# A change to a kernel

A Trainium2 kernel in raw Bass. Each change is traced through the code before it is run; then its result is given, and at the end why.

## The inputs

From the reference program:

~~~python
kernel_name = 'mk_flamingo_gated_d1_seqx_r4_9ecc74'
~~~

The reference program's inputs, by name, type and shape:

~~~text
x: float32 [16, 128, 512]
ctx_2048: float32 [16, 128, 512]
g_xattn: float32 [1]
g_ffn: float32 [1]
L0_xattn_Wq: float32 [128, 128]
L0_xattn_bq: float32 [128]
L0_xattn_Wk: float32 [128, 128]
L0_xattn_bk: float32 [128]
L0_xattn_Wv: float32 [128, 128]
L0_xattn_bv: float32 [128]
L0_xattn_Wo: float32 [128, 128]
L0_xattn_bo: float32 [128]
L0_ffn_gate_up_packed: int32 [2816, 64]
L0_ffn_gate_up_scales: float16 [4, 2816]
L0_ffn_down_packed: int32 [512, 176]
L0_ffn_down_scales: float16 [11, 512]
~~~

## The kernel

This version passes the check below. Parts that the changes do not touch are left out, as marked.

~~~python
from contextlib import ExitStack
import numpy as np
import concourse.bass as bass
from concourse import mybir
ALU = mybir.AluOpType
ACT = mybir.ActivationFunctionType
AXIS_X = mybir.AxisListType.X
F32 = mybir.dt.float32
F32R = mybir.dt.float32r
BF16 = mybir.dt.bfloat16
F16 = mybir.dt.float16
FP8E3 = mybir.dt.float8e3
U32 = mybir.dt.uint32
P = 128
B = 16
T = 512
HEADS = 8
KC = P // HEADS
ROT = KC // 2
KT = T // P
INNER = 1408
IT = INNER // P
GU = 2 * INNER // P
LN_EPS = 1e-5
RMS_EPS = 1e-6
# ... lines 26 to 32 stand in the diff
    with ExitStack() as ctx:
        sb = lambda name, shape, dt: ctx.enter_context(nc.sbuf_tensor(name, shape, dt))
        ps = lambda name, shape, dt: ctx.enter_context(nc.psum_tensor(name, shape, dt))
        sem = lambda name: ctx.enter_context(nc.semaphore(name))
        gu_words, dn_words = GU * T // 8, KT * INNER // 8
        words = gu_words + dn_words
        packed = sb("packed", [P, words], U32)
        part_a = sb("part_a", [P, words], U32)
        part_b = sb("part_b", [P, words], U32)
        sign = sb("sign", [P, words], U32)
        gu_vals = sb("gu_vals", [P, GU, 2, T // 2], BF16)
        dn_vals = sb("dn_vals", [P, KT, 2, INNER // 2], BF16)
        gu_sc16 = sb("gu_sc16", [KT * GU, P], F16)
# ... lines 46 to 66 left out
        with nc.Block() as block:
            @block.sync
            def _(sp):
# ... lines 70 to 75 left out
                sp.dma_start(keep["ident"][:], d["ident"]).then_inc(ident_in, 16)
            @block.vector
            def _(dve):
# ... lines 79 to 91 left out
                def scale_tile(buf, vals, scales, groups):
                    for odd in range(2):
                        out = buf[:, 0:groups * P].rearrange("p (g c two) -> p g c two", g=groups, two=2)[:, :, :, odd]
                        last = nc.vector.tensor_tensor(
                            out, vals[odd].rearrange("p (g c) -> p g c", g=groups),
                            scales.unsqueeze(2).to_broadcast([P, groups, P // 2]), ALU.mult)
                    last.then_inc(scaled, 1)
                def rest_tile(rest, head, tile_ps):
                    nc.vector.tensor_tensor(rest, tile_ps, head.bitcast(F32), ALU.subtract).then_inc(rests, 1)
                dve.wait_ge(vals_ok, 4)
                with dve.Fori(0, GU // 2) as i:
                    for p in range(2):
                        t = i * 2 + p
                        scale_tile(wtile[p], [gu_vals[:, bass.ds(t, 1), o, :].rearrange("p a c -> p (a c)") for o in range(2)],
                                   gu_sc[:, :, bass.ds(t, 1)].rearrange("p g a -> p (g a)"), KT)
                        dve.wait_ge(heads, t + 1)
                        rest_tile(keep["gu_rest"][:, :, bass.ds(t * P, P)], keep["gu_head"][:, :, bass.ds(t * P, P)],
                                  wt_ps[p][:])
                for n, (t, g0, groups) in enumerate(chunks):
                    p, at = n % 2, GU + n
                    scale_tile(wtile[p], [dn_vals[:, t, o, g0 * 64:(g0 + groups) * 64] for o in range(2)],
                               dn_sc[:, g0:g0 + groups, t], groups)
                    dve.wait_ge(heads, at + 1)
                    rest_tile(keep["dn_rest"][:, g0:g0 + groups, t * P:(t + 1) * P],
                              keep["dn_head"][:, g0:g0 + groups, t * P:(t + 1) * P], wt_ps[p][:, 0:groups, :])
            @block.scalar
            def _(act):
# ... lines 119 to 124 left out
                for odd, part, need in ((0, part_a, 4), (1, part_b, 6)):
                    act.wait_ge(bits, need)
                    by = part[:].bitcast(FP8E3)
                    nc.scalar.activation(gu_vals[:, :, odd, :], by[:, 0:4 * gu_words].rearrange("p (t c) -> p t c", t=GU),
                                         ACT.Copy).then_inc(vals_ok, 1)
                    nc.scalar.activation(dn_vals[:, :, odd, :], by[:, 4 * gu_words:].rearrange("p (t c) -> p t c", t=KT),
                                         ACT.Copy).then_inc(vals_ok, 1)
                with act.Fori(0, GU // 2) as i:
                    for p in range(2):
                        t = i * 2 + p
                        act.wait_ge(turned, t + 1)
                        nc.scalar.activation(keep["gu_head"][:, :, bass.ds(t * P, P)], wt_ps[p][:], ACT.Copy).then_inc(heads, 1)
                for n, (t, g0, groups) in enumerate(chunks):
                    act.wait_ge(turned, GU + n + 1)
                    nc.scalar.activation(keep["dn_head"][:, g0:g0 + groups, t * P:(t + 1) * P],
                                         wt_ps[n % 2][:, 0:groups, :], ACT.Copy).then_inc(heads, 1)
            @block.tensor
            def _(pe):
                pe.wait_ge(ident_in, 16)
                pe.wait_ge(scales_f32, 2)
                nc.tensor.transpose(sc_ps[:, 0:KT * GU], gu_sc32[:], keep["ident"][0:KT * GU, 0:KT * GU]).then_inc(scales_t, 1)
                nc.tensor.transpose(sc_ps[:, KT * GU:], dn_sc32[:], keep["ident"][0:IT * KT, 0:IT * KT]).then_inc(scales_t, 1)
                def turn(p, groups):
                    for k in range(groups):
                        last = nc.tensor.transpose(wt_ps[p][:, k, :], wtile[p][:, k * P:(k + 1) * P], keep["ident"][:])
                    last.then_inc(turned, 1)
                with pe.Fori(0, GU // 2) as i:
# ... lines 152 to 157 left out
def project(nc, d, keep):
    with ExitStack() as ctx:
        sb = lambda name, shape, dt: ctx.enter_context(nc.sbuf_tensor(name, shape, dt))
        ps = lambda name, shape, dt: ctx.enter_context(nc.psum_tensor(name, shape, dt))
        sem = lambda name: ctx.enter_context(nc.semaphore(name))
        wq, wk, wv = (sb(n, [P, P], F32) for n in ("wq", "wk", "wv"))
        bias_q, bias_qs, bias_k = (sb(n, [P, 1], F32) for n in ("bias_q", "bias_qs", "bias_k"))
        bias_v = sb("bias_v", [P, P], F32)
        eps = sb("ln_eps", [P, 1], F32)
        cos, sin = sb("cos", [P, T], F32), sb("sin", [P, T], F32)
        two = range(2)
        xt = [sb(f"xt{p}", [P, T], F32) for p in two]
        ct = [sb(f"ct{p}", [P, T], F32) for p in two]
        xn = [sb(f"xn{p}", [P, T], F32) for p in two]
        stats = [sb(f"stats{p}", [P, 6], F32) for p in two]
        moments = [sb(f"moments{p}", [P, 2], F32) for p in two]
        rstd = [sb(f"rstd{p}", [P, 2], F32) for p in two]
        proj = [sb(f"proj{p}", [P, 2, T], F32) for p in two]
# ... lines 176 to 182 stand in the diff
        const_in = sem("const_in")
        loaded = [sem(f"loaded{p}") for p in two]
        stored = [sem(f"stored{p}") for p in two]
        consts = sem("consts")
        stat = sem("stat")
        dev = sem("dev")
        inv = sem("inv")
        normed = sem("normed")
        projected = sem("projected")
        biased = sem("biased")
        swapped = sem("swapped")
        cosine = sem("cosine")
        rotated = sem("rotated")
# ... lines 196 to 198 left out
        v_ready = sem("v_ready")
        partner = [(i // KC) * KC + ((i % KC + ROT // 2) % ROT if i % KC < ROT else i % KC) for i in range(32)]
        with nc.Block() as block:
            @block.sync
            def _(sp):
                for out, name in ((wq, "wqT"), (wk, "wkT"), (wv, "wvT"), (cos, "cos"), (sin, "sin")):
                    sp.dma_start(out[:], d[name]).then_inc(const_in, 16)
                sp.dma_start(bias_q[:], d["bq"].rearrange("(p a) -> p a", a=1)).then_inc(const_in, 16)
                sp.dma_start(bias_k[:], d["bk"].rearrange("(p a) -> p a", a=1)).then_inc(const_in, 16)
                sp.dma_start(bias_v[:], d["bv"].rearrange("(a n) -> a n", a=1).to_broadcast([P, P])).then_inc(const_in, 16)
                def load(b, p):
                    sp.dma_start(xt[p][:], d["x"][bass.ds(b, 1)].rearrange("a p t -> (a p) t")).then_inc(loaded[p], 16)
                    sp.dma_start(ct[p][:], d["ctx"][bass.ds(b, 1)].rearrange("a p t -> (a p) t")).then_inc(loaded[p], 16)
# ... lines 212 to 218 stand in the diff
                    for p in two:
                        b = i * 2 + p
                        sp.wait_ge(projected, b + 1)
                        load(b + 2, p)
                        sp.wait_ge(rests, 2 * b + 2)
                        sp.wait_ge(v_ready, b + 1)
                        store(b, p)
                for p in two:
                    b = B - 2 + p
                    sp.wait_ge(rests, 2 * b + 2)
                    sp.wait_ge(v_ready, b + 1)
                    store(b, p)
                for p in two:
                    sp.wait_ge(stored[p], 32 * (B // 2))
            def vector_step(dve, i, p, first):
# ... lines 234 to 237 left out
                dve.sem_inc(passed, 1)
# ... lines 239 to 241 left out
                dve.wait_ge(inv, b + 1)
                nc.vector.tensor_scalar(xn[p][:], xt[p][:], moments[p][:, 0:1], rstd[p][:, 1:2], ALU.subtract,
                                        ALU.mult).then_inc(normed, 1)
            def vector_rotate(dve, i, p, first):
                b = i * 2 + p
                for w in two:
                    dve.wait_ge(biased, b * 2 + w + 1)
                    if not first:
                        dve.wait_ge(rests, b * 2 - 4 + w + 1)
                    dve.sem_inc(passed, 1)
                    nc.vector.stream_shuffle(swap[p][:, w], proj[p][:, w], partner).then_inc(swapped, 1)
                    dve.wait_ge(swapped, b * 4 + 2 * w + 1)
                    nc.vector.tensor_tensor(swap[p][:, w], swap[p][:, w], sin[:], ALU.mult).then_inc(swapped, 1)
# ... lines 255 to 263 stand in the diff
                    nc.vector.tensor_tensor(swap[p][:, w], swap[p][:, w], by_cos[p][:, w], ALU.add).then_inc(rotated, 1)
            @block.vector
            def _(dve):
# ... lines 267 to 272 stand in the diff
                vector_step(dve, 1, 0, False)
                vector_rotate(dve, 0, 1, True)
                vector_step(dve, 1, 1, False)
                with dve.Fori(1, B // 2 - 1) as i:
                    for p in two:
                        vector_rotate(dve, i, p, False)
                        vector_step(dve, i + 1, p, False)
                for p in two:
                    vector_rotate(dve, B // 2 - 1, p, False)
            def scalar_dev(act, i, p):
                b = i * 2 + p
                act.wait_ge(stat, b * 2 + 2)
                nc.scalar.activation(rstd[p][:, 0:1], moments[p][:, 1:2], ACT.Sqrt, bias=eps[:]).then_inc(dev, 1)
            def scalar_split(act, i, p, first):
                b = i * 2 + p
                act.wait_ge(projected, b + 1)
                if not first:
# ... lines 290 to 292 left out
                for w in two:
                    act.wait_ge(rotated, b * 2 + w + 1)
                    if not first:
                        act.wait_ge(stored[p], i * 32)
                    nc.scalar.activation(split[p][:, w, 0], swap[p][:, w], ACT.Copy).then_inc(heads, 1)
            @block.scalar
            def _(act):
                act.wait_ge(consts, 2)
# ... lines 301 to 306 left out
                with act.Fori(1, B // 2 - 1) as i:
# ... lines 308 to 310 left out
                for p in two:
                    scalar_split(act, B // 2 - 1, p, False)
            def pool_step(pool, i, p, first):
                b = i * 2 + p
                for w in two:
                    pool.wait_ge(biased, b * 2 + w + 1)
                    nc.gpsimd.tensor_tensor(by_cos[p][:, w], proj[p][:, w], cos[:], ALU.mult).then_inc(cosine, 1)
                for w in two:
                    pool.wait_ge(heads, b * 2 + w + 1)
                    if not first:
                        pool.wait_ge(stored[p], i * 32)
# ... lines 322 to 324 left out
            def _(pool):
# ... lines 326 to 328 left out
                with pool.Fori(1, B // 2) as i:
                    for p in two:
                        pool_step(pool, i, p, False)
            def tensor_step(pe, i, p, first):
# ... lines 333 to 335 left out
                if not first:
                    pe.wait_ge(biased, b * 2 - 2)
                    pe.wait_ge(v_ready, b - 1)
                nc.tensor.matmul(q_ps[p][:], wq[:], xn[p][:], start=True, stop=True)
                nc.tensor.matmul(k_ps[p][:], wk[:], ct[p][:], start=True, stop=True)
                for k in range(KT):
                    last = nc.tensor.matmul(v_ps[p][:, k * P:(k + 1) * P], ct[p][:, k * P:(k + 1) * P], wv[:],
                                            start=True, stop=True)
                last.then_inc(projected, 1)
            @block.tensor
            def _(pe):
# ... lines 347 to 349 left out
                with pe.Fori(1, B // 2) as i:
                    for p in two:
                        tensor_step(pe, i, p, False)
UNITS = 4
SCORE_UNITS = 3
TILES = HEADS * KT
HALF_LOADS = 2 * 2 * PARTS
def score_tiles(unit, slot):
    if unit >= SCORE_UNITS:
        return []
    n, slots = unit * QUAD + slot, SCORE_UNITS * QUAD
    return [(t // KT, t % KT, t) for t in range(TILES * n // slots, TILES * (n + 1) // slots)]
def attend(nc, d, keep):
    with ExitStack() as ctx:
        sb = lambda name, shape, dt: ctx.enter_context(nc.sbuf_tensor(name, shape, dt))
# ... lines 365 to 379 stand in the diff
        attn = sb("attn", [P, T], F32)
        wo = [sb(f"wo{q}", [P, P], F32) for q in two]
        bias_o, gate_bias = sb("bias_o", [P, 1], F32), sb("gate_bias", [P, 1], F32)
        gate_in = sb("gate_in", [P, 2], F32)
        st_ps = [ps(f"st_ps{p}", [P, 2, T], F32) for p in two]
        s_ps = [ps(f"s_ps{p}", [P, T], F32) for p in two]
        pv_ps = ps("pv_ps", [P, T], F32)
        misc_ps = ps("misc_ps", [P, T], F32)
        const_in = sem("const2_in")
# ... lines 389 to 396 stand in the diff
        max_neg = sem("max_neg")
        max_in = [sem(f"max_in{p}") for p in two]
        st_done = sem("st_done")
        expd = sem("expd")
# ... lines 401 to 407 stand in the diff
        quad_done = sem("quad_done")
        mixed = sem("mixed")
        attn_ok = sem("attn_ok")
# ... lines 411 to 417 stand in the diff
                for stack, which, parts in ((q_stack, 0, (0, 0, 1)), (k_stack, 1, (0, 1, 0))):
                    for odd in two:
                        for c, part in enumerate(parts):
# ... lines 421 to 456 stand in the diff
                for q in two:
                    for j in range(QUAD):
                        rows = slice((q * QUAD + j) * KC, (q * QUAD + j + 1) * KC)
                        sp.dma_start(wo[q][2 * KC * j:2 * KC * j + KC, :], d["woT"][rows, :]).then_inc(const_in, 16)
                sp.dma_start(bias_o[:], d["bo"].rearrange("(p a) -> p a", a=1)).then_inc(const_in, 16)
                sp.dma_start(gate_in[:, 0:1], d["g_xattn"].rearrange("(a n) -> a n", a=1).to_broadcast([P, 1])).then_inc(const_in, 16)
                sp.dma_start(gate_in[:, 1:2], d["g_ffn"].rearrange("(a n) -> a n", a=1).to_broadcast([P, 1])).then_inc(const_in, 16)
# ... lines 464 to 492 stand in the diff
                    if n == TILES // 2:
# ... lines 494 to 506 stand in the diff
                at = b * UNITS + half
# ... lines 508 to 514 stand in the diff
                    kt = 2 * (half % 2) + k
                    rows = slice(2 * KC * j, 2 * KC * (j + 1))
                    last = nc.tensor.matmul(pv_ps[rows, :], v_ones[p][:, kt, quad * QUAD + j, :], probs[half % 2][:, j, k, :],
                                            start=(kt == 0), stop=(kt == KT - 1))
                if k == 1:
                    last.then_inc(pv_done, 1)
            def mix(pe, b, p):
                pe.wait_ge(quad_done, b * 2 + 2)
                pe.wait_ge(max_neg, b + 2 if not (isinstance(b, int) and b == B - 1) else B)
                for q in two:
                    last = nc.tensor.matmul(misc_ps[:], wo[q][:], heads_out[q][:], start=(q == 0), stop=(q == 1))
                last.then_inc(mixed, 1)
            def tensor_step(pe, b, p, first, last):
                for unit in range(UNITS):
                    for slot in range(QUAD):
                        at = b * 16 + unit * QUAD + slot
                        if unit == 0 and slot == 0:
                            pe.wait_ge(max_in[p], (b // 2 if isinstance(b, int) else (b - p) // 2) * 32 + 32)
# ... lines 533 to 543 stand in the diff
                            if unit == SCORE_UNITS and slot == 0:
                                turn_max(pe, b + 1, 1 - p, first)
                        if slot % 2 and not (first and unit == 0):
                            if unit:
                                values(pe, unit, b, p, unit - 1, slot // 2)
                            else:
                                values(pe, unit, b - 1, 1 - p, UNITS - 1, slot // 2)
                        if unit == 2 and slot == 2 and not first:
                            mix(pe, b - 1, 1 - p)
            @block.tensor
            def _(pe):
                pe.wait_ge(const_in, 16 * 11)
                score(pe, 0, 0, [(t // KT, t % KT, t) for t in range(TILES)])
# ... lines 557 to 559 left out
                with pe.Fori(1, B // 2 - 1) as i:
                    for p in two:
                        tensor_step(pe, i * 2 + p, p, False, False)
                tensor_step(pe, B - 2, 0, False, False)
                tensor_step(pe, B - 1, 1, False, True)
                for k in two:
                    values(pe, 0, B - 1, 1, UNITS - 1, k)
                mix(pe, B - 1, 1)
            def quad_out(act, b, quad):
                act.wait_ge(pv_done, b * UNITS + 2 * quad + 2)
                if not (isinstance(b, int) and b == 0 and quad == 0):
                    act.wait_ge(quad_done, b * 2 + quad)
                nc.scalar.activation(sums_of[:], pv_ps[:], ACT.Copy).then_inc(pv_out, 1)
            def quad_inverse(act, b, quad):
                act.wait_ge(sums_up, b * 2 + quad + 1)
                nc.scalar.activation(scale_of[:], scale_of[:], ACT.Ln).then_inc(logs, 1)
                act.wait_ge(logs, b * 2 + quad + 1)
                nc.scalar.activation(scale_of[:], scale_of[:], ACT.Exp, scale=-1.0).then_inc(inverses, 1)
            def gate(act, b):
                act.wait_ge(mixed, b + 1)
                if not (isinstance(b, int) and b == 0):
                    act.wait_ge(x_ok, b)
                nc.scalar.activation(attn[:], misc_ps[:], ACT.Identity, bias=gate_bias[:], scale=keep["gates"][:, 0:1]).then_inc(attn_ok, 1)
            def scalar_step(act, b, p, first):
                for unit in range(UNITS):
                    done = (b - 1, 1) if unit == 1 else (b, 0)
                    for slot in range(QUAD):
                        if slot == 0 and unit % 2 and not (first and unit == 1):
                            quad_out(act, *done)
                        at = b * 16 + unit * QUAD + slot
                        act.wait_ge(st_done, at + 1)
                        if slot == 0 and not (first and unit < 2):
                            act.wait_ge(pv_done, b * UNITS + unit - 1)
                        nc.scalar.activation(probs[unit % 2][:, slot], st_ps[slot % 2][:], ACT.Exp).then_inc(expd, 1)
                        if slot == 2 and unit % 2 and not (first and unit == 1):
                            quad_inverse(act, *done)
                        if slot == 0 and unit == 3 and not first:
                            gate(act, b - 1)
            @block.scalar
# ... lines 599 to 605 stand in the diff
                with act.Fori(1, B // 2) as i:
                    for p in two:
                        scalar_step(act, i * 2 + p, p, False)
                quad_out(act, B - 1, 1)
                quad_inverse(act, B - 1, 1)
                gate(act, B - 1)
            def maxima(dve, b, p, tiles):
                for head, qt, n in tiles:
# ... lines 614 to 626 stand in the diff
                nc.vector.stream_shuffle(scale_of[:], sums_of[:], spread).then_inc(sums_up, 1)
            def quad_scale(dve, b, quad):
                dve.wait_ge(inverses, b * 2 + quad + 1)
                if not (isinstance(b, int) and b == 0):
                    dve.wait_ge(mixed, b)
                nc.vector.tensor_tensor(heads_out[quad][:], sums_of[:], scale_of[:], ALU.mult).then_inc(quad_done, 1)
            def vector_step(dve, b, p, first, last):
                for unit in range(UNITS):
                    done = (b - 1, 1) if unit == 1 else (b, 0)
                    for slot in range(QUAD):
                        if not last:
                            maxima(dve, b + 1, 1 - p, score_tiles(unit, slot))
                        if unit % 2 and not (first and unit == 1):
                            if slot == 0:
                                quad_sums(dve, *done)
                            if slot == 3:
                                quad_scale(dve, *done)
                        if unit == SCORE_UNITS and slot == 1 and not last:
# ... lines 645 to 651 stand in the diff
                dve.wait_ge(const_in, 16 * 11)
                dve.wait_ge(gated, 1)
                nc.vector.tensor_tensor(gate_bias[:], bias_o[:], keep["gates"][:, 0:1], ALU.mult).then_inc(blank, 1)
                maxima(dve, 0, 0, [(t // KT, t % KT, t) for t in range(TILES)])
                negate(dve, 0, 0)
                vector_step(dve, 0, 0, True, False)
                vector_step(dve, 1, 1, False, False)
                with dve.Fori(1, B // 2 - 1) as i:
                    for p in two:
                        vector_step(dve, i * 2 + p, p, False, False)
                vector_step(dve, B - 2, 0, False, False)
# ... lines 663 to 696 stand in the diff
        ps = lambda name, shape, dt: ctx.enter_context(nc.psum_tensor(name, shape, dt))
        sem = lambda name: ctx.enter_context(nc.semaphore(name))
        two = range(2)
        groups = B // GROUP
        xg = [sb(f"xg{p}", [P, GROUP, T], F32) for p in two]
        xn = sb("xn_ffn", [P, GROUP, T], F32)
        stats = sb("stats_ffn", [P, GROUP, 6], F32)
        moments = sb("moments_ffn", [P, GROUP, 2], F32)
        rstd = sb("rstd_ffn", [P, 2, GROUP], F32)
        eps = sb("eps_ffn", [P, 2], F32)
        x_head = sb("x_head", [P, KT, T], F32R)
        x_rest = sb("x_rest", [P, KT, T], F32R)
        x_bf16 = sb("x_bf16", [P, KT, T], BF16)
# ... lines 710 to 720 left out
        consts = sem("consts3")
# ... lines 722 to 739 left out
        stored = [sem(f"stored3{p}") for p in two]
        with nc.Block() as block:
            @block.sync
            def _(sp):
                def load(g, p):
                    sp.dma_start(xg[p][:], keep["x_dram"][bass.ds(g * GROUP, GROUP)].rearrange("j p t -> p j t")).then_inc(xg_in[p], 16)
                def store(g, p):
                    sp.wait_ge(y_ok, g * GROUP + GROUP)
                    sp.dma_start(d["out"][bass.ds(g * GROUP, GROUP)].rearrange("j p t -> p j t"), y_out[p][:]).then_inc(stored[p], 16)
                for p in two:
                    load(p, p)
                with sp.Fori(0, groups // 2 - 1) as i:
                    for p in two:
                        g = i * 2 + p
                        store(g, p)
                        load(g + 2, p)
                for p in two:
                    store(groups - 2 + p, p)
                for p in two:
                    sp.wait_ge(stored[p], 16 * (groups // 2))
            def normalise(dve, g, i, p):
# ... lines 761 to 769 left out
                for j in range(GROUP):
                    nc.vector.tensor_scalar(xn[:, j, :], xg[p][:, j, :], moments[:, j, 0:1], rstd[:, 1, j:j + 1],
                                            ALU.subtract, ALU.mult).then_inc(normed, 1)
            def vector_group(dve, i, p, last):
# ... lines 774 to 778 left out
                for t in range(IT):
                    at = g * IT + t
                    dve.wait_ge(silu_ok, at + 1)
                    if not (isinstance(g, int) and g == 0 and t < 2):
                        dve.wait_ge(h_bf16s, at - 1)
                    nc.vector.tensor_tensor(hidden[t % 2][:], gu_ps[t % 2][:, 1], silu[t % 2][:], ALU.mult).then_inc(hid_ok, 1)
                    dve.wait_ge(h_heads, at + 1)
                    nc.vector.tensor_tensor(h_rest[t % 2][:], hidden[t % 2][:], h_head[t % 2][:].bitcast(F32),
                                            ALU.subtract).then_inc(h_rests, 1)
                    if t == IT // 2 and not last:
# ... lines 789 to 792 left out
                nc.vector.tensor_scalar(rms[:, 2, :], rms[:, 2, :], keep["gates"][:, 1:2], None, ALU.mult).then_inc(scaled, 1)
                dve.wait_ge(scaled, g * 2 + 2)
                if not (isinstance(i, int) and i == 0):
                    dve.wait_ge(stored[p], i * 16)
                for j in range(GROUP):
                    nc.vector.scalar_tensor_tensor(y_out[p][:, j, :], y_ps[:, j, :], rms[:, 2, j:j + 1], xg[p][:, j, :],
                                                   ALU.mult, ALU.add).then_inc(y_ok, 1)
            @block.vector
            def _(dve):
                nc.vector.memset(eps[:, 0:1], LN_EPS).then_inc(consts, 1)
                nc.vector.memset(eps[:, 1:2], RMS_EPS).then_inc(consts, 1)
# ... lines 804 to 806 left out
                if groups > 4:
                    with dve.Fori(1, groups // 2 - 1) as i:
# ... lines 809 to 815 left out
            def scalar_group(act, g, last):
# ... lines 817 to 820 left out
                for t in range(IT):
                    at = g * IT + t
                    act.wait_ge(gu_done, at + 1)
                    nc.scalar.activation(silu[t % 2][:], gu_ps[t % 2][:, 0], ACT.Silu).then_inc(silu_ok, 1)
                    act.wait_ge(hid_ok, at + 1)
                    if not (isinstance(g, int) and g == 0 and t < 2):
                        act.wait_ge(down, at - 1)
                    nc.scalar.activation(h_head[t % 2][:], hidden[t % 2][:], ACT.Copy).then_inc(h_heads, 1)
                    nc.scalar.activation(h_bf16[t % 2][:], hidden[t % 2][:], ACT.Copy).then_inc(h_bf16s, 1)
                    if t == IT // 2 and not last:
# ... lines 831 to 837 left out
            def _(act):
                act.wait_ge(consts, 2)
                deviations(act, 0)
                scalar_group(act, 0, False)
                with act.Fori(1, groups - 1) as g:
                    scalar_group(act, g, False)
                scalar_group(act, groups - 1, True)
            def gate_up(pe, g, t):
                at = g * IT + t
# ... lines 847 to 849 left out
                elif t > 1:
                    pe.wait_ge(hid_ok, at - 1)
                for half, col in ((0, t * P), (1, INNER + t * P)):
                    for k in range(KT):
                        head = keep["gu_head"][:, k, col:col + P]
                        nc.tensor.matmul(gu_ps[t % 2][:, half], head, x_head[:, k], start=(k == 0), stop=False)
                        nc.tensor.matmul(gu_ps[t % 2][:, half], head, x_rest[:, k], start=False, stop=False)
                    for k in range(KT):
                        last = nc.tensor.matmul(gu_ps[t % 2][:, half], keep["gu_rest"][:, k, col:col + P], x_bf16[:, k],
                                                start=False, stop=(k == KT - 1))
                last.then_inc(gu_done, 1)
            def project_down(pe, g, t, first):
                at = g * IT + t
                pe.wait_ge(h_heads, at + 1)
                pe.wait_ge(h_rests, at + 1)
                pe.wait_ge(h_bf16s, at + 1)
                if t == 0 and not first:
                    pe.wait_ge(y_ok, g * GROUP)
                for j in range(GROUP):
                    cols = slice(j * P, (j + 1) * P)
                    for n, (h, w) in enumerate(((h_head, "dn_head"), (h_rest, "dn_head"), (h_bf16, "dn_rest"))):
                        last = nc.tensor.matmul(y_ps[:, j, :], h[t % 2][:, cols], keep[w][:, t, :],
                                                start=(t == 0 and n == 0), stop=(t == IT - 1 and n == 2))
                last.then_inc(down, 1)
            def tensor_group(pe, g, first):
                pe.wait_ge(normed, g * GROUP + GROUP)
                if not first:
                    pe.wait_ge(hid_ok, g * IT)
                for k in range(KT):
                    for j in range(GROUP):
                        last = nc.tensor.transpose(gu_ps[k // 2][:, k % 2, j * P:(j + 1) * P], xn[:, j, k * P:(k + 1) * P],
                                                   keep["ident"][:])
                    last.then_inc(turned, 1)
                for t in range(IT):
                    gate_up(pe, g, t)
                    if t:
                        project_down(pe, g, t - 1, first)
                project_down(pe, g, IT - 1, first)
            @block.tensor
            def _(pe):
                tensor_group(pe, 0, True)
                with pe.Fori(1, groups) as g:
                    tensor_group(pe, g, False)
def build(nc, d):
    with ExitStack() as ctx:
        sb = lambda name, shape, dt: ctx.enter_context(nc.sbuf_tensor(name, shape, dt))
        keep = {
            "ident": sb("ident", [P, P], F32),
            "gates": sb("gates", [P, 2], F32),
            "gu_head": sb("gu_head", [P, KT, 2 * INNER], F32R),
            "gu_rest": sb("gu_rest", [P, KT, 2 * INNER], BF16),
# ... lines 901 to 909 stand in the diff
        attend(nc, d, keep)
        feed_forward(nc, d, keep)
def kernel(**inputs):
    import concourse.bacc as bacc
    from concourse.bass_utils import run_bass_kernel_spmd
    a = {k: np.ascontiguousarray(v) for k, v in inputs.items()}
    theta = (1.0 / np.float32(10000.0) ** (np.arange(0, ROT, 2, dtype=np.float32) / np.float32(ROT))).astype(np.float32)
    angle = np.arange(T, dtype=np.float32)[None, :] * np.concatenate([theta, theta])[:, None]
    turn = np.concatenate([-np.ones(ROT // 2, np.float32), np.ones(ROT // 2, np.float32)])[:, None]
    cos = np.concatenate([np.cos(angle), np.ones((KC - ROT, T), np.float32)])
    sin = np.concatenate([np.sin(angle) * turn, np.zeros((KC - ROT, T), np.float32)])
    arrays = {
        "x": a["x"], "ctx": a["ctx_2048"], "g_xattn": a["g_xattn"], "g_ffn": a["g_ffn"],
# ... lines 923 to 927 left out
        "cos": np.tile(cos, (HEADS, 1)).astype(np.float32), "sin": np.tile(sin, (HEADS, 1)).astype(np.float32),
# ... lines 929 to 931 left out
    d = {name: nc.dram_tensor(name + "_dram", v.shape, mybir.dt.from_np(v.dtype), kind="ExternalInput").ap()
         for name, v in arrays.items()}
    d["out"] = nc.dram_tensor("out_dram", (B, P, T), F32, kind="ExternalOutput").ap()
# ... lines 935 to 937 left out
~~~

## The check

Each version is built for the chip and then run in the instruction-level simulator with its race detector on. The run must end, and the outputs must be finite and agree with the reference within bounds. A version can fail by a data race, a semaphore race, a deadlock, NaN or inf, wrong values, a read of memory that it has not written, or a refusal by the build. The simulator fills memory that was never written with NaN and refuses most reads of bytes that still belong to an earlier tile.

## Change 1, to the kernel above

~~~diff
--- before.py
+++ after.py
@@ -26,7 +26,7 @@
 SCORE_SCALE = KC ** -0.5
 STACK = 64
 PARTS = 3
-MAX_ROW = PARTS * KC
+MAX_ROW = P - 1
 QUAD = 4
 GROUP = 4
 def unpack_weights(nc, d, keep):
@@ -176,7 +176,7 @@
         swap = [sb(f"swap{p}", [P, 2, T], F32) for p in two]
         by_cos = [sb(f"by_cos{p}", [P, 2, T], F32) for p in two]
         split = [sb(f"split{p}", [P, 2, 2, T], F32R) for p in two]
-        vt = [sb(f"vt{p}", [P, T], F32) for p in two]
+        vt = [sb(f"vt{p}", [P, KT, HEADS, 2 * KC], F32) for p in two]
         q_ps = [ps(f"q_ps{p}", [P, T], F32) for p in two]
         k_ps = [ps(f"k_ps{p}", [P, T], F32) for p in two]
         v_ps = [ps(f"v_ps{p}", [P, T], F32) for p in two]
@@ -212,7 +212,8 @@
                 def store(b, p):
                     sp.dma_start(keep["qk_dram"][bass.ds(b, 1)].rearrange("a w s p t -> p (a w s) t"),
                                  split[p][:].bitcast(F32).rearrange("p w s t -> p (w s) t")).then_inc(stored[p], 16)
-                    sp.dma_start(keep["v_dram"][bass.ds(b, 1)].rearrange("a p t -> (a p) t"), vt[p][:]).then_inc(stored[p], 16)
+                    sp.dma_start(keep["v_dram"][bass.ds(b, 1)].rearrange("a p t -> (a p) t"),
+                                 vt[p][:].rearrange("p k h c -> p (k h c)")).then_inc(stored[p], 16)
                 for p in two:
                     load(p, p)
                 with sp.Fori(0, B // 2 - 1) as i:
@@ -255,9 +256,10 @@
                 dve.wait_ge(projected, b + 1)
                 if not first:
                     dve.wait_ge(stored[p], i * 32)
-                nc.vector.tensor_tensor(vt[p][:].rearrange("p (k c) -> p k c", k=KT),
-                                        v_ps[p][:].rearrange("p (k c) -> p k c", k=KT),
-                                        bias_v[:].unsqueeze(1).to_broadcast([P, KT, P]), ALU.add).then_inc(v_ready, 1)
+                nc.vector.tensor_tensor(vt[p][:, :, :, 0:KC],
+                                        v_ps[p][:].rearrange("p (k h c) -> p k h c", k=KT, c=KC),
+                                        bias_v[:].rearrange("p (h c) -> p h c", c=KC).unsqueeze(1).to_broadcast([P, KT, HEADS, KC]),
+                                        ALU.add).then_inc(v_ready, 1)
                 for w in two:
                     dve.wait_ge(swapped, b * 4 + 2 * w + 2)
                     dve.wait_ge(cosine, b * 2 + w + 1)
@@ -267,6 +269,9 @@
                 dve.wait_ge(const_in, 16 * 8)
                 nc.vector.tensor_scalar(bias_qs[:], bias_q[:], SCORE_SCALE, None, ALU.mult).then_inc(consts, 1)
                 nc.vector.memset(eps[:], LN_EPS).then_inc(consts, 1)
+                for p in two:
+                    nc.vector.memset(vt[p][:], 1.0).then_inc(consts, 1)
+                dve.wait_ge(consts, 4)
                 vector_step(dve, 0, 0, True)
                 vector_step(dve, 0, 1, True)
                 vector_rotate(dve, 0, 0, True)
@@ -365,15 +370,13 @@
         ps = lambda name, shape, dt: ctx.enter_context(nc.psum_tensor(name, shape, dt))
         sem = lambda name: ctx.enter_context(nc.semaphore(name))
         two = range(2)
-        q_stack = [sb(f"q_stack{p}", [P, HEADS // 2, T], F32R) for p in two]
+        q_stack = [sb(f"q_stack{p}", [P, HEADS, T], F32R) for p in two]
         k_stack = [sb(f"k_stack{p}", [P, HEADS // 2, T], F32R) for p in two]
-        v_in = [sb(f"v_in{p}", [P, KT, HEADS, KC], F32) for p in two]
         v_ones = [sb(f"v_ones{p}", [P, KT, HEADS, 2 * KC], F32) for p in two]
-        x_in = [sb(f"x_in{p}", [P, T], F32) for p in two]
-        x_out = [sb(f"x_out{p}", [P, T], F32) for p in two]
+        x_res = [sb(f"x_res{p}", [P, T], F32) for p in two]
         probs = [sb(f"probs{p}", [P, QUAD, 2, T], F32) for p in two]
-        row_max = [sb(f"row_max{p}", [P, 2, HEADS // 2, KT], F32) for p in two]
-        neg_max = [sb(f"neg_max{p}", [2 * HEADS // 2 * KT, P], F32R) for p in two]
+        row_max = [sb(f"row_max{p}", [P, HEADS, KT], F32) for p in two]
+        neg_max = [sb(f"neg_max{p}", [HEADS * KT, P], F32R) for p in two]
         sums_of = sb("pv_sb", [P, T], F32)
         scale_of = sb("scale_of", [P, T], F32)
         heads_out = [sb(f"heads_out{q}", [P, T], F32) for q in two]
@@ -389,8 +392,8 @@
         blank = sem("blank")
         gated = sem("gated")
         half_in = [[sem(f"half_in{p}{h}") for h in two] for p in two]
-        vx_in = [sem(f"vx_in{p}") for p in two]
-        v_set = sem("v_set")
+        v_in = [sem(f"v_in{p}") for p in two]
+        x_in = [sem(f"x_in{p}") for p in two]
         scored = sem("scored")
         maxed = sem("maxed")
         max_turned = sem("max_turned")
@@ -401,7 +404,6 @@
         pv_done = sem("pv_done")
         pv_out = sem("pv_out")
         passed = sem("passed2")
-        pool_passed = sem("pool_passed")
         sums_up = sem("sums_up")
         logs = sem("logs")
         inverses = sem("inverses")
@@ -411,7 +413,6 @@
         x_ok = sem("x_ok")
         x_stored = [sem(f"x_stored{p}") for p in two]
         spread = [KC + i % KC for i in range(32)]
-        max_rows = HEADS // 2 * KT
         with nc.Block() as block:
             def load_half(sp, b, p, h):
                 slots = slice(2 * h, 2 * h + 2)
@@ -421,36 +422,27 @@
                             src = keep["qk_dram"][bass.ds(b, 1), which, part].rearrange(
                                 "a (j two c) t -> (a two) c j t", two=2, c=KC)[odd, :, slots, :]
                             at = STACK * odd + KC * c
-                            sp.dma_start(stack[p][at:at + KC, slots, :].bitcast(F32), src).then_inc(half_in[p][h], 16)
-            def load_vx(sp, b, p):
-                sp.dma_start(v_in[p][:].rearrange("p k h c -> p (k h c)"),
-                             keep["v_dram"][bass.ds(b, 1)].rearrange("a p t -> (a p) t")).then_inc(vx_in[p], 16)
-                sp.dma_start(x_in[p][:], d["x"][bass.ds(b, 1)].rearrange("a p t -> (a p) t")).then_inc(vx_in[p], 16)
+                            rows = stack[p][at:at + KC, :, :].bitcast(F32)
+                            if which == 0:
+                                rows = rows.rearrange("c (j two) t -> c j two t", two=2)[:, :, odd, :]
+                            sp.dma_start(rows[:, slots, :], src).then_inc(half_in[p][h], 16)
+            def load_v(sp, b, p):
+                sp.dma_start(v_ones[p][:].rearrange("p k h c -> p (k h c)"),
+                             keep["v_dram"][bass.ds(b, 1)].rearrange("a p t -> (a p) t")).then_inc(v_in[p], 16)
             def load_max(sp, b, p):
                 sp.wait_ge(max_neg, b + 1)
-                for odd in two:
-                    row = STACK * odd + MAX_ROW
-                    sp.dma_start(q_stack[p][row:row + 1, :, :].bitcast(F32).rearrange("a j t -> a (j t)"),
-                                 neg_max[p][odd * max_rows:(odd + 1) * max_rows, :].bitcast(F32)).then_inc(max_in[p], 16)
-            def store_x(sp, b, p):
-                sp.wait_ge(x_ok, b + 1)
-                sp.dma_start(keep["x_dram"][bass.ds(b, 1)].rearrange("a p t -> (a p) t"), x_out[p][:]).then_inc(x_stored[p], 16)
-            def sync_step(sp, b, p, first, last):
+                sp.dma_start(q_stack[p][MAX_ROW:MAX_ROW + 1, :, :].bitcast(F32).rearrange("a h t -> a (h t)"),
+                             neg_max[p][:].bitcast(F32)).then_inc(max_in[p], 16)
+            def sync_step(sp, b, p, first, ahead):
                 if not first:
                     sp.wait_ge(st_done, b * 16)
-                    if not last:
-                        load_half(sp, b + 1, 1 - p, 1)
-                if not last and not first:
-                    sp.wait_ge(v_set, b)
-                    sp.wait_ge(x_ok, b)
-                    store_x(sp, b - 1, 1 - p)
-                    load_vx(sp, b + 1, 1 - p)
-                elif last:
-                    store_x(sp, b - 1, 1 - p)
-            def sync_late(sp, b, p, ahead):
+                    load_half(sp, b + 1, 1 - p, 1)
+                    sp.wait_ge(pv_done, b * UNITS)
+                    load_v(sp, b + 1, 1 - p)
                 if ahead:
                     sp.wait_ge(st_done, b * 16 + 8)
                     load_half(sp, b + 2, p, 0)
+                load_max(sp, b + 1, 1 - p)
             @block.sync
             def _(sp):
                 sp.wait_ge(blank, 6)
@@ -464,29 +456,17 @@
                 for b in two:
                     load_half(sp, b, b, 0)
                     load_half(sp, b, b, 1)
-                    load_vx(sp, b, b)
+                    load_v(sp, b, b)
                 load_max(sp, 0, 0)
-                sync_step(sp, 0, 0, True, False)
-                sync_late(sp, 0, 0, True)
-                load_max(sp, 1, 1)
-                sync_step(sp, 1, 1, False, False)
-                sync_late(sp, 1, 1, True)
-                load_max(sp, 2, 0)
+                sync_step(sp, 0, 0, True, True)
+                sync_step(sp, 1, 1, False, True)
                 with sp.Fori(1, B // 2 - 1) as i:
                     for p in two:
-                        b = i * 2 + p
-                        sync_step(sp, b, p, False, False)
-                        sync_late(sp, b, p, True)
-                        load_max(sp, b + 1, 1 - p)
+                        sync_step(sp, i * 2 + p, p, False, True)
                 sync_step(sp, B - 2, 0, False, False)
-                load_max(sp, B - 1, 1)
-                sync_step(sp, B - 1, 1, False, True)
-                store_x(sp, B - 1, 1)
-                for p in two:
-                    sp.wait_ge(x_stored[p], 16 * (B // 2))
             def score(pe, b, p, tiles):
                 for head, qt, n in tiles:
-                    rows = slice(STACK * (head % 2), STACK * (head % 2) + MAX_ROW)
+                    rows = slice(0, MAX_ROW)
                     at = b * TILES + n
                     if n == 0:
                         pe.wait_ge(half_in[p][0], (b // 2 if isinstance(b, int) else (b - p) // 2) * 16 * HALF_LOADS + 16 * HALF_LOADS)
@@ -494,13 +474,13 @@
                         pe.wait_ge(half_in[p][1], (b // 2 if isinstance(b, int) else (b - p) // 2) * 16 * HALF_LOADS + 16 * HALF_LOADS)
                     if not (isinstance(b, int) and at < 2):
                         pe.wait_ge(maxed, at - 1)
-                    nc.tensor.matmul(s_ps[n % 2][:], q_stack[p][rows, head // 2, qt * P:(qt + 1) * P],
+                    nc.tensor.matmul(s_ps[n % 2][:], q_stack[p][rows, head, qt * P:(qt + 1) * P],
                                      k_stack[p][rows, head // 2, :], start=True, stop=True).then_inc(scored, 1)
             def turn_max(pe, b, p, first):
                 pe.wait_ge(maxed, b * TILES + TILES)
                 if not first:
                     pe.wait_ge(attn_ok, b - 1)
-                nc.tensor.transpose(misc_ps[0:2 * max_rows, 0:P], row_max[p][:].rearrange("p a j k -> p (a j k)"),
+                nc.tensor.transpose(misc_ps[0:HEADS * KT, 0:P], row_max[p][:].rearrange("p h k -> p (h k)"),
                                     keep["ident"][:]).then_inc(max_turned, 1)
             def values(pe, unit, b, p, half, k):
                 quad = half // 2
@@ -508,7 +488,7 @@
                 if k == 0:
                     pe.wait_ge(expd, at * QUAD + QUAD)
                     if half == 0:
-                        pe.wait_ge(v_set, b + 1)
+                        pe.wait_ge(v_in[p], (b // 2 if isinstance(b, int) else (b - p) // 2) * 16 + 16)
                     if half % 2 == 0 and not (isinstance(b, int) and b == 0 and quad == 0):
                         pe.wait_ge(pv_out, b * 2 + quad)
                 for j in range(QUAD):
@@ -533,11 +513,10 @@
                         if not (first and unit == 0 and slot < 2):
                             pe.wait_ge(expd, at - 1)
                         head = (unit // 2) * QUAD + slot
-                        rows = slice(STACK * (head % 2), STACK * (head % 2) + MAX_ROW + 1)
                         for k in range(2):
                             kt = 2 * (unit % 2) + k
-                            mm = nc.tensor.matmul(st_ps[slot % 2][:, k, :], k_stack[p][rows, head // 2, kt * P:(kt + 1) * P],
-                                                  q_stack[p][rows, head // 2, :], start=True, stop=True)
+                            mm = nc.tensor.matmul(st_ps[slot % 2][:, k, :], k_stack[p][:, head // 2, kt * P:(kt + 1) * P],
+                                                  q_stack[p][:, head, :], start=True, stop=True)
                         mm.then_inc(st_done, 1)
                         if not last:
                             score(pe, b + 1, 1 - p, score_tiles(unit, slot))
@@ -599,7 +578,7 @@
             def _(act):
                 act.wait_ge(const_in, 16 * 11)
                 nc.scalar.activation(keep["gates"][:], gate_in[:], ACT.Tanh).then_inc(gated, 1)
-                nc.scalar.preload_act_table(ACT.Ln)
+                nc.scalar.preload_act_table_set("natural_log_exp_and_others")
                 act.wait_ge(blank, 7)
                 scalar_step(act, 0, 0, True)
                 scalar_step(act, 1, 1, False)
@@ -614,13 +593,13 @@
                     dve.wait_ge(scored, b * TILES + n + 1)
                     if n == 0 and not (isinstance(b, int) and b < 2):
                         dve.wait_ge(max_turned, b - 1)
-                    nc.vector.tensor_reduce(row_max[p][:, head % 2, head // 2, qt:qt + 1], s_ps[n % 2][:], AXIS_X,
+                    nc.vector.tensor_reduce(row_max[p][:, head, qt:qt + 1], s_ps[n % 2][:], AXIS_X,
                                             ALU.max).then_inc(maxed, 1)
             def negate(dve, b, p):
                 dve.wait_ge(max_turned, b + 1)
                 if not (isinstance(b, int) and b < 2):
                     dve.wait_ge(max_in[p], (b // 2 if isinstance(b, int) else (b - p) // 2) * 32)
-                nc.vector.tensor_scalar(neg_max[p][:], misc_ps[0:2 * max_rows, 0:P], -1.0, None, ALU.mult).then_inc(max_neg, 1)
+                nc.vector.tensor_scalar(neg_max[p][:], misc_ps[0:HEADS * KT, 0:P], -1.0, None, ALU.mult).then_inc(max_neg, 1)
             def quad_sums(dve, b, quad):
                 dve.wait_ge(pv_out, b * 2 + quad + 1)
                 dve.sem_inc(passed, 1)
@@ -645,7 +624,9 @@
                             negate(dve, b + 1, 1 - p)
             @block.vector
             def _(dve):
-                for tile in (*q_stack, *k_stack):
+                for tile in q_stack:
+                    nc.vector.memset(tile[:].bitcast(F32), 0.0).then_inc(blank, 1)
+                for tile in k_stack:
                     nc.vector.memset(tile[:].bitcast(F32), 1.0).then_inc(blank, 1)
                 for tile in wo:
                     nc.vector.memset(tile[:], 0.0).then_inc(blank, 1)
@@ -663,34 +644,26 @@
                 vector_step(dve, B - 1, 1, False, True)
                 quad_sums(dve, B - 1, 1)
                 quad_scale(dve, B - 1, 1)
-            def set_v(pool, b, p, first):
-                pool.wait_ge(vx_in[p], (b // 2 if isinstance(b, int) else (b - p) // 2) * 32 + 32)
-                if not first:
-                    pool.wait_ge(pv_done, b * UNITS - UNITS)
-                pool.sem_inc(pool_passed, 1)
-                nc.gpsimd.tensor_copy(v_ones[p][:, :, :, 0:KC], v_in[p][:]).then_inc(v_set, 1)
-            def residual(pool, b, p, first):
+            def load_x(pool, b, p):
+                pool.dma_start(x_res[p][:], d["x"][bass.ds(b, 1)].rearrange("a p t -> (a p) t")).then_inc(x_in[p], 16)
+            def residual(pool, b, p, i, load):
+                pool.wait_ge(x_in[p], i * 16 + 16)
                 pool.wait_ge(attn_ok, b + 1)
-                if not first:
-                    pool.wait_ge(x_stored[p], (b // 2 if isinstance(b, int) else (b - p) // 2) * 16)
-                nc.gpsimd.tensor_tensor(x_out[p][:], x_in[p][:], attn[:], ALU.add).then_inc(x_ok, 1)
+                nc.gpsimd.tensor_tensor(x_res[p][:], x_res[p][:], attn[:], ALU.add).then_inc(x_ok, 1)
+                pool.wait_ge(x_ok, b + 1)
+                pool.dma_start(keep["x_dram"][bass.ds(b, 1)].rearrange("a p t -> (a p) t"), x_res[p][:]).then_inc(x_stored[p], 16)
+                pool.wait_ge(x_stored[p], i * 16 + 16)
+                if load:
+                    load_x(pool, b + 2, p)
             @block.gpsimd
             def _(pool):
                 for p in two:
-                    nc.gpsimd.memset(v_ones[p][:], 1.0).then_inc(keep["v_blank"], 1)
-                pool.wait_ge(keep["v_blank"], 2)
-                set_v(pool, 0, 0, True)
-                set_v(pool, 1, 1, True)
-                residual(pool, 0, 0, True)
-                set_v(pool, 2, 0, False)
-                residual(pool, 1, 1, True)
-                set_v(pool, 3, 1, False)
-                with pool.Fori(1, B // 2 - 1) as i:
-                    for p in two:
-                        residual(pool, i * 2 + p, p, False)
-                        set_v(pool, i * 2 + p + 2, p, False)
-                for p in two:
-                    residual(pool, B - 2 + p, p, False)
+                    load_x(pool, p, p)
+                with pool.Fori(0, B // 2 - 1) as i:
+                    for p in two:
+                        residual(pool, i * 2 + p, p, i, True)
+                for p in two:
+                    residual(pool, B - 2 + p, p, B // 2 - 1, False)
 def feed_forward(nc, d, keep):
     with ExitStack() as ctx:
         sb = lambda name, shape, dt: ctx.enter_context(nc.sbuf_tensor(name, shape, dt))
@@ -901,9 +874,8 @@
             "dn_head": sb("dn_head", [P, IT, T], F32R),
             "dn_rest": sb("dn_rest", [P, IT, T], BF16),
             "qk_dram": nc.dram_tensor("qk_scratch", [B, 2, 2, P, T], F32).ap(),
-            "v_dram": nc.dram_tensor("v_scratch", [B, P, T], F32).ap(),
+            "v_dram": nc.dram_tensor("v_scratch", [B, P, KT * HEADS * 2 * KC], F32).ap(),
             "x_dram": nc.dram_tensor("x_scratch", [B, P, T], F32).ap(),
-            "v_blank": ctx.enter_context(nc.semaphore("v_blank")),
         }
         unpack_weights(nc, d, keep)
         project(nc, d, keep)
~~~

### Trace

1. Inventory, in diff order.
- `MAX_ROW` goes from 48 to 127.
- `vt` grows to `[P, KT, HEADS, 2*KC]`. Its store is flattened to 1024 columns, its add writes columns 0:KC, and two memsets on `consts` with a wait for 4 are new.
- In `attend`, `q_stack` doubles to 8 heads, `v_in` tiles go, and `x_in`/`x_out` become `x_res`. `row_max` is reshaped, and `neg_max` keeps its shape.
- Semaphores: `vx_in`, `v_set`, `pool_passed` and `v_blank` go, while `v_in` and `x_in` become semaphores.
- `load_half` addresses q by head, `load_v` fills `v_ones`, and `load_max` becomes one DMA. `sync_step` absorbs `sync_late` and the stores.
- `score`, `turn_max`, and the St matmul take new operands, and `values` a new wait.
- The activation preload changes to a named set.
- `maxima` and `negate` are reindexed, and `q_stack` is zeroed.
- Pool now loads, adds and stores x. `v_scratch` widens to 1024.

2. `vt` path. The add's shapes are [128,4,8,16] for `vt[:, :, :, 0:KC]`, for `v_ps` split as (k h c), and for `bias_v` with a zero step on k. Each has three free dimensions at most and one PSUM input, which VectorE may take. Who writes columns 16..31? `nc.vector.memset(vt[p][:], 1.0)` does, and `dve.wait_ge(consts, 4)` stands before the first step. The store waits `v_ready`, whose increment follows that wait. Could `act.wait_ge(consts, 2)` now be met by a memset of `vt`? VectorE is strict FIFO, so the first two increments are those of `bias_qs` and `eps`. That is ordered.

3. SBUF in `attend`, in bytes per partition.
- Kept: 512 + 8 + 45056 + 22528 + 22528 + 11264 = 101896.
- Local: q 32768, k 16384, `v_ones` 8192, `x_res` 4096, probs 32768, `row_max` 256, `neg_max` 1024, `pv_sb` and `scale_of` 4096, `heads_out` 4096, `attn` 2048, wo 1024, small ones 16; the sum is 106768.
- Total 208664 against about 208 KiB. It fits by about 4,100, and rounding a few small tiles does not use that up.

4. Stack layout. For which == 0, `rows` becomes [16,4,2,512] and picks `odd`, giving heads 2j+odd. The slots slice yields [16,2,512], equal to the source. Even heads fill q rows 0..47 and odd heads 64..111; the other rows are zero by the new memset. k rows 48..63 and 112..127 are 1.0. Does the other head's k pollute a score over rows 0..126? It meets zero in q, so no. Row 127 of k is 1.0 and row 127 of q is the negated maximum, so the exponent's operand is right. The memsets precede the loads through `sp.wait_ge(blank, 6)`: 2+2+2 = 6, and the gate bias gives 7.

5. Maxima layout. `row_max` is (h k) = 32 columns; the transpose gives 32 rows of 128. `neg_max[p][:]` holds 4096 elements and the destination `[1, 8*512]` also holds 4096, in order h, qt, q. Scores write nothing to row 127 and read only 0..126, so `load_max` beside them does not collide.

6. `max_in` counts. The old `load_max` looped `for odd in two`, two DMAs of 16, so 32 per image. The new one issues one:
`neg_max[p][:].bitcast(F32)).then_inc(max_in[p], 16)`
so image 0 brings `max_in[0]` to 16. Who waits on it? In `tensor_step`:
`pe.wait_ge(max_in[p], (b // 2 if isinstance(b, int) else (b - p) // 2) * 32 + 32)`
This line stands in the printed kernel just above line 533, and the diff's hunk starts at 533 without touching it. `negate` also keeps `* 32` as a context line. Is there another increment of `max_in`? No printed line has one, and the lines left out in `attend` (557 to 559) are in the tensor block's first steps.

7. Run by hand. PE does all 32 scores of image 0. DVE runs `maxima(0)`; `turn_max` for image 0 presumably stands in lines 557 to 559, which are left out. `negate(0)` brings `max_neg` to 1. SP's `load_max(sp, 0, 0)` waits `max_neg >= 1`, issues, and `max_in[0]` = 16. PE enters `tensor_step(0, 0)`, unit 0 slot 0, and waits `max_in[0] >= 32`. The next increment of `max_in[0]` is in `load_max(2, 0)`, called by `sync_step(1, 1)`. Before it, SP in `sync_step(0, 0, True, True)` waits `st_done >= 8`, and `st_done` comes only from PE's matmuls after the blocked wait. PE waits for SP, and SP waits for PE.

8. Could the one DMA count as 32? The Trainium skill's DMA page says the engines it uses together bring the semaphore up by its completion increment, here 16, whatever the shape. So the value stops at 16. ScalarE stays at `st_done >= 1`, DVE in step 0 waits for `scored` of image 1, and Pool waits for `attn_ok >= 1`. Nothing frees the cycle.

9. Remaining places. `values` waits `v_in[p]` at 16 per image, and `load_v` gives 16; these agree. `load_v(b+1)` waits `pv_done >= 4b`, which covers the reads of image b-1 in that buffer. Pool's `load_x` follows `x_stored >= 16(i+1)`, and `x_in` gives 16 per image, waited at `i * 16 + 16`. `gate` waits `x_ok` before rewriting `attn`. The Pool add and its DMA have `x_ok` between them. Pool's last wait also drains the x stores that SP used to drain.

10. Build side. `preload_act_table_set("natural_log_exp_and_others")` names a set that the Trainium skill's ScalarE page lists as holding exp and ln. Whether the builder has that method is not shown; the name is plausible. K = 127 from partition 0 is within the array, and DMA into row 127 has no engine start rule printed against it.

11. Weighing. The one certain fault is the mismatch between 16 per image on `max_in` and the unchanged wait of 32. It is met at the first St matmul of image 0 on every schedule. No data race or wrong value comes before it, since the earlier phases check out. The small rival is a refusal over the preload call. The forecast is that the kernel builds and then hangs in the attention phase.

Verdict before the run: it deadlocks (chance of passing: 3 in 100).

### Result

The version deadlocked.

~~~text
DeadlockException: Deadlock detected!
simulate(): machine quiescent with 30 timeline(s) still parked — deadlock:
  core 0 I-1029: parked on SemWait { wait: SyncWait { sync_type: semaphore, id: 148, ant_name: Some("st_done"), wait_mode: sem_ge_imm, wait_value: Some(8), wait_reg: None }, receive_overhead_ns: 0 }
  core 0 I-1385: parked on SemWait { wait: SyncWait { sync_type: semaphore, id: 146, ant_name: Some("max_in0"), wait_mode: sem_ge_imm, wait_value: Some(32), wait_reg: None }, receive_overhead_ns: 29 }
  core 0 I-2581: parked on SemWait { wait: SyncWait { sync_type: semaphore, id: 148, ant_name: Some("st_done"), wait_mode: sem_ge_imm, wait_value: Some(1), wait_reg: None }, receive_overhead_ns: 8 }
[cut]
~~~

## Trying a fix

Step 6 found it: the `max_in0` wait for 32 is TensorE's, while `load_max` now adds only 16 per image. The parked `st_done` waits for 8 and 1 are SP's and ScalarE's. Both readers need 16 per image, `negate` included; the message is cut after three waits.

~~~diff
--- before.py
+++ after.py
@@ -510,5 +510,5 @@
                         at = b * 16 + unit * QUAD + slot
                         if unit == 0 and slot == 0:
-                            pe.wait_ge(max_in[p], (b // 2 if isinstance(b, int) else (b - p) // 2) * 32 + 32)
+                            pe.wait_ge(max_in[p], (b // 2 if isinstance(b, int) else (b - p) // 2) * 16 + 16)
                         if not (first and unit == 0 and slot < 2):
                             pe.wait_ge(expd, at - 1)
@@ -599,5 +599,5 @@
                 dve.wait_ge(max_turned, b + 1)
                 if not (isinstance(b, int) and b < 2):
-                    dve.wait_ge(max_in[p], (b // 2 if isinstance(b, int) else (b - p) // 2) * 32)
+                    dve.wait_ge(max_in[p], (b // 2 if isinstance(b, int) else (b - p) // 2) * 16)
                 nc.vector.tensor_scalar(neg_max[p][:], misc_ps[0:HEADS * KT, 0:P], -1.0, None, ALU.mult).then_inc(max_neg, 1)
             def quad_sums(dve, b, quad):
~~~

Image b gets its maximum row at 16 * (b // 2) + 16, and `negate` waits for exactly the b // 2 earlier loads of its buffer. The next load on that semaphore follows `st_done` of the image that last used it, so neither count can be met early. The remaining risk is a fault later in the run, in the reordered x and v loads or in the 127-row scores; their counts and ordering agree on the printed lines. Chance of passing: 88 in 100.

The patched version passed the check.

The run confirms that the deadlock is gone and that the relaid buffers, counts and orderings hold under the check; the patched version was not run on a chip. The patch cures the fault: it gives up no overlap and keeps the single maximum DMA. Both waits were changed in one run, so neither hunk was tested alone. The printed lines show no other wait on `max_in` to mend.

## Why change 1 failed

The rule is from the code: a wait must not ask for more than the increments that can arrive ahead of it. Before the change the loop `for odd in two` sent two DMAs per image, which matched both waits. The Trainium skill's DMA page gives the total per DMA as its completion increment, whatever its shape, so a chip would hang too (not run).

The trace in hindsight. The forecast was right, and steps 6 and 7, which decided it, hold. Step 3's total recounts: 101896 + 106768 = 208664, leaving about 4,100. Step 7 leaned on left-out lines for the first `turn_max` ("presumably stands in lines 557 to 559"), and step 10 left the preload method open. That the program was simulated settles the preload doubt and the space question; the patched version, whose repair touches neither, agrees. Step 6 also named the stale `* 32` in `negate`, which the patched version corrects. Step 1 errs where it says that `sync_step` absorbs the stores: it absorbs `sync_late` and the calls of `load_max` after the first, while the x stores move to Pool, as the last item of that step says. Step 8 has the right total, but on a DMA that SP issues the engines used do not always bring all of it: with k engines in use the issuing sequencer itself adds the other 16 - k.

To carry over. When a change alters how much a semaphore is raised per trip, recount every wait on that semaphore, including those in unchanged lines of other engines, against the new total at the first trip and at the later ones. `negate` skips its wait for the first two images, so its stale count would have shown only at image 2.
